# A change to a kernel

A Trainium2 kernel in Tile for eight cores. Each change is traced through the code before it is run; then its result is given, and at the end why.

## The inputs

From the reference program:

~~~python
kernel_name = 'mk_hybrid_d1_jaxref_r8_39ab5f'
~~~

The reference program's inputs, by name, type and shape, before any split over the cores:

~~~text
L0_attn_a_content: bfloat16 [4, 1024, 128]
L0_attn_a_Wq: bfloat16 [128, 128]
L0_attn_a_Wk: bfloat16 [128, 128]
L0_attn_a_Wv: bfloat16 [128, 128]
L0_attn_b_w_qkv: bfloat16 [384, 128]
L0_attn_b_w_out: bfloat16 [128, 128]
L0_attn_b_b_out: bfloat16 [128]
L0_ffn_router_w: bfloat16 [128, 8]
L0_ffn_expert_bias: bfloat16 [8]
L0_ffn_w1: bfloat16 [8, 128, 128]
L0_ffn_w2: bfloat16 [8, 128, 128]
L0_ffn_w3: bfloat16 [8, 128, 128]
L0_ffn_sw1: bfloat16 [128, 128]
L0_ffn_sw2: bfloat16 [128, 128]
L0_ffn_sw3: bfloat16 [128, 128]
~~~

## The kernel

This version passes the check below. Lines that stand in the diff are not repeated here, as marked.

~~~python
import math
import numpy as np
import concourse.bass as bass
import concourse.tile as tile
from concourse import mybir
F32 = mybir.dt.float32
BF16 = mybir.dt.bfloat16
I32 = mybir.dt.int32
U32 = mybir.dt.uint32
ALU = mybir.AluOpType
AF = mybir.ActivationFunctionType
AX = mybir.AxisListType
P = 128
H = 16
HD = 8
NE = 8
EPS = 1e-5
SCALE = HD ** -0.5
GROUPS = [list(range(8))]
def input_shard_spec():
    return {}
def _rope_table():
    inv = (1.0 / 10000.0 ** (np.arange(0, HD, 2, dtype=np.float32) / np.float32(HD))).astype(np.float32)
    t = np.arange(1024, dtype=np.float32)
    fr = t[:, None] * inv[None, :]
    c = np.cos(fr).T.astype(np.float32)
    s = np.sin(fr).T.astype(np.float32)
    cc = np.tile(np.concatenate([c, c], axis=0), (H, 1))
    ss = np.tile(np.concatenate([s, s], axis=0), (H, 1))
    return np.ascontiguousarray(np.stack([cc, ss], axis=1).reshape(P, 2, 2, 512).astype(np.float32))
def kernel(tc, ins, outs):
    nc = tc.nc
    out = outs[0]
    x_in = ins["L0_attn_a_content"].rearrange("b (h n) d -> b h n d", h=2)
    rtab = nc.inline_tensor(_rope_table())
    htab = nc.inline_tensor(np.repeat((np.arange(8) % 2).astype(np.float32), P).reshape(8, P, 1))
# ... lines 37 to 42 stand in the diff
        wk = st.enter_context(tc.sbuf_pool(name="wk", bufs=2))
        pp = st.enter_context(tc.sbuf_pool(name="pp", bufs=8))
        psS = st.enter_context(tc.psum_pool(name="psS", bufs=2))
        psY = st.enter_context(tc.psum_pool(name="psY", bufs=1))
        psH = st.enter_context(tc.psum_pool(name="psH", bufs=3))
        def mps(shape, dt=F32):
            return psH.tile(shape, dt, name="hps", tag="hps")
        def hps(shape, dt=F32):
            return psH.tile(shape, dt, name="hps", tag="hps")
        st.enter_context(tc.manual_schedule())
        ones = cp.tile([P, P], BF16, name="ones")
        ident = cp.tile([P, P], BF16, name="ident")
        identf = cp.tile([P, P], F32, name="identf")
        hmask = cp.tile([P, H, P], BF16, name="hmask")
        iota_e = cp.tile([P, NE], F32, name="iota_e")
        nc.gpsimd.memset(ones[:], 1.0)
        nc.gpsimd.affine_select(out=ident[:], in_=ones[:], pattern=[[-1, P]], compare_op=ALU.is_equal, fill=0.0, base=0, channel_multiplier=1)
        hone = cp.tile([P, H, 1], BF16, name="hone")
        nc.gpsimd.affine_select(out=hone[:], in_=ones[:, 0:H].rearrange("p (h o) -> p h o", o=1), pattern=[[-HD, H], [0, 1]], compare_op=ALU.is_ge, fill=0.0, base=0, channel_multiplier=1)
        nc.gpsimd.affine_select(out=hmask[:], in_=hone[:].broadcast_to([P, H, P]), pattern=[[HD, H], [0, P]], compare_op=ALU.is_ge, fill=0.0, base=HD - 1, channel_multiplier=-1)
        nc.gpsimd.iota(iota_e[:], pattern=[[1, NE]], base=0, channel_multiplier=0, allow_small_or_imprecise_dtypes=True)
        xn = cp.tile([P, 8, P], BF16, name="xn")
        wa = cp.tile([P, 3, P], BF16, name="wa")
        for j, n in ((1, "Wk"), (0, "Wq"), (2, "Wv")):
            nc.scalar.dma_start(out=wa[:, j, :], in_=ins["L0_attn_a_" + n][:, :])
        for b in (0, 2):
            nc.sync.dma_start(out=xn[:, b:b + 2, :], in_=x_in[bass.ds(batch, 1), bass.ds(half, 1), b * P:(b + 2) * P, :].rearrange("o q (b p) d -> p (o q b) d", p=P))
        nc.sync.dma_start(out=xn[:, 4:8, :], in_=x_in[bass.ds(batch, 1), bass.ds(1 - half, 1), :, :].rearrange("o q (b p) d -> p (o q b) d", p=P))
        flag = cp.tile([P, 1], F32, name="flag")
        nc.sync.dma_start(out=flag[:], in_=htab[bass.ds(pid, 1), :, :].rearrange("o p f -> (o p) f"))
        wq_raw = cp.tile([P, 4, P], BF16, name="wq_raw")
        nc.sync.dma_start(out=wq_raw[:, 0:3, :], in_=ins["L0_attn_b_w_qkv"].rearrange("(b e) d -> e b d", e=P))
        nc.sync.dma_start(out=wq_raw[:, 3, :], in_=ins["L0_attn_b_w_out"][:, :])
        rw = cp.tile([P, NE], BF16, name="rw")
        nc.sync.dma_start(out=rw[:], in_=ins["L0_ffn_router_w"][:, :])
        rwf = cp.tile([P, NE], F32, name="rwf")
        ebias = cp.tile([P, NE], F32, name="ebias")
        nc.gpsimd.dma_start(out=ebias[:], in_=ins["L0_ffn_expert_bias"].rearrange("(o e) -> o e", o=1).broadcast_to([P, NE]))
        bout = cp.tile([P, P], F32, name="bout")
        nc.gpsimd.dma_start(out=bout[:], in_=ins["L0_attn_b_b_out"].rearrange("(o e) -> o e", o=1).broadcast_to([P, P]))
        w1 = cp.tile([P, 9, P], BF16, name="w1")
        w3 = cp.tile([P, 9, P], BF16, name="w3")
        w2 = cp.tile([P, 9, P], BF16, name="w2")
        for t, r, sh in ((w1, "L0_ffn_w1", "L0_ffn_sw1"), (w3, "L0_ffn_w3", "L0_ffn_sw3"), (w2, "L0_ffn_w2", "L0_ffn_sw2")):
            nc.sync.dma_start(out=t[:, 8, :], in_=ins[sh][:, :])
            nc.sync.dma_start(out=t[:, 0:8, :], in_=ins[r].rearrange("e d h -> d e h"))
        rope = cp.tile([P, 2, 2, 512], F32, name="rope")
        nc.sync.dma_start(out=rope[:, :, 0, :], in_=rtab[:, :, bass.ds(half, 1), :].rearrange("p a o t -> p a (o t)"))
        nc.sync.dma_start(out=rope[:, :, 1, :], in_=rtab[:, :, bass.ds(1 - half, 1), :].rearrange("p a o t -> p a (o t)"))
        def rsqrt(mv, n):
# ... lines 93 to 121 stand in the diff
            v = cp.tile([P, n, H, HD + 1], BF16, name=name)
            nc.gpsimd.memset(v[:, :, :, HD:HD + 1], 1.0)
            return v
        def normalized(x, mv, r, n):
            res = []
            for b in range(n):
                xl = wk.tile([P, P], BF16, name="xl", tag="xl", bufs=6)
                normalize(xl[:], x[:, b, :], mv, r, b)
                res.append(xl)
            return res
        def transposed(dst, xls, eng):
            pt = mps([P, len(xls), P], BF16)
            for b, xl in enumerate(xls):
                nc.tensor.transpose(out=pt[:, b, :], in_=xl[:], identity=ident[:])
            copy(eng, dst, pt[:].rearrange("p b t -> p (b t)"))
        def copy(eng, o, i):
# ... lines 138 to 170 stand in the diff
            def mm(self, o, l, r):
                if self.t is None:
                    self.t = psY.tile([P, self.n, H, HD + 1], F32, name="y", tag="y")
                b, h, d = o
                nc.tensor.matmul(out=self.t[:, b, h, d], lhsT=l, rhs=r, start=self.first, stop=False, skip_group_check=True)
                self.first = False
        def attention(yb, y0, qm, n, keys, g0=None, opens=False, done=None, before=None):
            nq = n * P
            U = 1024 // nq
            every_d, ones_d, v_d = slice(0, HD + 1), slice(HD, HD + 1), slice(0, HD)
            def values(pt, pd, V, kblk, h0):
                for u in range(U):
                    h = h0 + u
                    for qb in range(n):
                        l = pt[:, u, qb * P:(qb + 1) * P]
                        if g0 is None or kblk is None or kblk < g0 + qb:
                            yb.mm((y0 + qb, h, every_d), l, V[:, h, :])
                        else:
                            yb.mm((y0 + qb, h, ones_d), l, V[:, h, HD:HD + 1])
                            if kblk == g0 + qb:
                                yb.mm((y0 + qb, h, v_d), pd[:, u, :], V[:, h, 0:HD])
            tiles = [(k, h0) for k in keys for h0 in range(0, H, U)]
# ... lines 193 to 220 stand in the diff
            nq = n * P
            mv, r = ln_stats(x, n)
# ... lines 223 to 237 stand in the diff
            g = wk.tile([P, n, NE], BF16, name="g", tag="g")
            mx = wk.tile([P, n], F32, name="mx", tag="mx")
            ex = wk.tile([P, n, NE], F32, name="ex", tag="ex")
            sm = wk.tile([P, n], F32, name="sm", tag="sm")
            sel = wk.tile([P, n, NE], F32, name="sel", tag="sel")
            t8 = wk.tile([P, n, 8], F32, name="t8", tag="t8")
# ... lines 244 to 269 stand in the diff
            h1, h3, tha = {}, {}, {}
            def up(w, es):
                t = hps([P, EG, nq])
                for k, e in enumerate(es):
                    nc.tensor.matmul(out=t[:, k, :], lhsT=w[:, e, :], rhs=xTh[:], start=True, stop=True, skip_group_check=True)
                return t
            def up1(i):
                if i == len(groups) - 1:
                    t = hps([P, 2, nq])
                    for j, w in ((0, w1), (1, w3)):
                        nc.tensor.matmul(out=t[:, j, :], lhsT=w[:, 8, :], rhs=xTh[:], start=True, stop=True, skip_group_check=True)
                    h1[i], h3[i] = t[:, 0:1, :], t[:, 1:2, :]
                else:
                    h1[i] = up(w1, groups[i])[:]
# ... lines 284 to 357 stand in the diff
        qma = [cp.tile([P, H, n * P], BF16, name=f"qma{c}") for c, (b0, n) in enumerate(CHK)]
        wT = cp.tile([P, 4, P], BF16, name="wT")
        wrot = cp.tile([P, 2, P], BF16, name="wrot")
        mv0 = cp.tile([P, 2, 2], F32, name="mv0")
        mv1 = cp.tile([P, 6, 2], F32, name="mv1")
        for b in range(2):
            bn(xn[:, b, :], mv0, b)
        r0 = rsqrt(mv0, 2)
        transposed(xaT[0][:], normalized(xn[:, 0:2, :], mv0, r0, 2), "act")
        def project(c):
            pk = hps([P, 2, 2 * P])
            nc.tensor.matmul(out=pk[:, 0, :], lhsT=wa[:, 1, :], rhs=xaT[c][:], start=True, stop=True, skip_group_check=True)
            if c < 2:
                nc.tensor.matmul(out=pk[:, 1, :], lhsT=wa[:, 0, :], rhs=xaT[c][:], start=True, stop=True, skip_group_check=True)
            return pk
        def values_a(c):
            pv = hps([P, 2, P])
            for b2 in range(2):
                nc.tensor.matmul(out=pv[:, b2, :], lhsT=xaT[c][:, b2 * P:(b2 + 1) * P], rhs=wa[:, 2, :], start=True, stop=True, skip_group_check=True)
# ... lines 377 to 431 stand in the diff
        qmb = [cp.tile([P, H, n * P], BF16, name=f"qmb{c}") for c, (b0, n) in enumerate(CHK)]
        every = [cp.tile([P, 8, n * P], BF16, name=f"every{c}") for c, (b0, n) in enumerate(CHK)]
        own_done, all_done = [False] * 3, [False] * 3
        def rotated(dst, xT, j, o, b0, n):
            nq = n * P
            pos = b0 * P
            pk = hps([P, 2, nq])
            nc.tensor.matmul(out=pk[:, 0, :], lhsT=wT[:, j, :], rhs=xT, start=True, stop=True, skip_group_check=True)
# ... lines 440 to 481 stand in the diff
            nc.gpsimd.tensor_tensor(out=x2[c][:], in0=x2[c][:], in1=bout[:].rearrange("p (o d) -> p o d", o=1).broadcast_to([P, n, P]), op=ALU.add)
        every2 = [cp.tile([P, 8, n, P], BF16, name=f"every2_{c}") for c, (b0, n) in enumerate(CHK)]
        def behind_b(yb, y0, c):
# ... lines 485 to 502 stand in the diff
                (recv,) = cc.sems
                cc.remote_dma_broadcast_einops(every2[c][:], xo[:], remote_sem=recv, repeat="R p b f -> S p R b f")
                cc.wait_inc(recv, 16, acquire=[every2[c][:]])
# ... lines 506 to 516 stand in the diff
            order = list(range(8))
# ... lines 518 to 529 stand in the diff
                need(all_done if o else own_done, kc)
                last = o == os[-1]
                attention(yb, y0, lambda: qmb[c], CHK[c][1], keys_b(kc, (o,)), opens=kw.get("opens", False) and o == os[0],
                          done=kw.get("done") if last else None)
        yb = YBank(3)
        part(yb, 0, 0, 0, opens=True)
        part(yb, 0, 0, 1)
        part(yb, 2, 1, 0)
        part(yb, 0, 0, 2, done=behind_b(yb, 0, 0))
        part(yb, 2, 1, 1)
        part(yb, 2, 1, 2, done=behind_b(yb, 2, 1))
        yb2 = YBank(1)
# ... lines 542 to 547 stand in the diff
~~~

## The check

Each version is built for the chip and then run in the instruction-level simulator with its race detector on. The run must end, and the outputs must be finite and agree with the reference within bounds. A version can fail by a data race, a semaphore race, a deadlock, NaN or inf, wrong values, a read of memory that it has not written, or a refusal by the build. The simulator fills memory that was never written with NaN and refuses most reads of bytes that still belong to an earlier tile. Tile gives a tile its slot at its first write; tiles of one tag take their slots in the order in which the code first writes them, while other ready work may be reordered; a deadlock over slots is found when the kernel is built.

## Change 1, to the kernel above

~~~diff
--- before.py
+++ after.py
@@ -37,6 +37,21 @@
     pid = nc.sync.partition_id()
     batch, half = pid // 2, pid % 2
     vpid = nc.vector.partition_id()
+    class Vec:
+        def __init__(self):
+            self.now, self.t = 0.0, 0.0
+        def __getattr__(self, name):
+            def call(**kw):
+                size = 1
+                for d in kw["out"].shape[1:]:
+                    size *= d
+                if name == "bn_stats":
+                    size = P
+                fast = name == "tensor_tensor" and size >= 1024 and kw["out"].dtype == BF16
+                self.t = max(self.t, self.now + 0.3) + 0.13 + size * (0.56e-3 if fast else 1.04e-3)
+                return getattr(nc.vector, name)(**kw)
+            return call
+    vec = Vec()
     from contextlib import ExitStack
     with ExitStack() as st:
         cp = st.enter_context(tc.sbuf_pool(name="cp", bufs=1))
@@ -93,29 +108,29 @@
             v = wk.tile([P, n], F32, name="rs_v", tag=f"rs_v{n}")
             y = wk.tile([P, n], F32, name="rs_y", tag=f"rs_y{n}")
             t = wk.tile([P, n], F32, name="rs_t", tag=f"rs_t{n}")
-            nc.vector.tensor_scalar(out=v[:], in0=mv[:, :, 1], scalar1=EPS, scalar2=None, op0=ALU.add)
-            nc.vector.tensor_scalar(out=y[:].bitcast(I32), in0=v[:].bitcast(I32), scalar1=1, scalar2=None, op0=ALU.logical_shift_right)
-            nc.vector.tensor_scalar(out=y[:].bitcast(I32), in0=y[:].bitcast(I32), scalar1=-1.0, scalar2=float(0x5F3759DF), op0=ALU.mult, op1=ALU.add)
+            vec.tensor_scalar(out=v[:], in0=mv[:, :, 1], scalar1=EPS, scalar2=None, op0=ALU.add)
+            vec.tensor_scalar(out=y[:].bitcast(I32), in0=v[:].bitcast(I32), scalar1=1, scalar2=None, op0=ALU.logical_shift_right)
+            vec.tensor_scalar(out=y[:].bitcast(I32), in0=y[:].bitcast(I32), scalar1=-1.0, scalar2=float(0x5F3759DF), op0=ALU.mult, op1=ALU.add)
             for _ in range(2):
-                nc.vector.tensor_tensor(out=t[:], in0=y[:], in1=y[:], op=ALU.mult)
-                nc.vector.scalar_tensor_tensor(out=t[:], in0=t[:], scalar=-0.5, in1=v[:], op0=ALU.mult, op1=ALU.mult)
-                nc.vector.scalar_tensor_tensor(out=y[:], in0=t[:], scalar=1.5, in1=y[:], op0=ALU.add, op1=ALU.mult)
+                vec.tensor_tensor(out=t[:], in0=y[:], in1=y[:], op=ALU.mult)
+                vec.scalar_tensor_tensor(out=t[:], in0=t[:], scalar=-0.5, in1=v[:], op0=ALU.mult, op1=ALU.mult)
+                vec.scalar_tensor_tensor(out=y[:], in0=t[:], scalar=1.5, in1=y[:], op0=ALU.add, op1=ALU.mult)
             return y
         def bn(x, mv, b):
             st6 = wk.tile([P, 6], F32, name="st6", tag="st6", bufs=4)
-            nc.vector.bn_stats(out=st6[:], in_=x)
-            nc.vector.bn_aggr(out=mv[:, b, :], in_=st6[:])
+            vec.bn_stats(out=st6[:], in_=x)
+            vec.bn_aggr(out=mv[:, b, :], in_=st6[:])
         def ln_stats(x, n):
             mv = wk.tile([P, n, 2], F32, name="mv", tag=f"mv_{n}")
             for b in range(n):
                 bn(x[:, b, :], mv, b)
             return mv, rsqrt(mv, n)
         def normalize(dst, x, mv, r, b):
-            nc.vector.tensor_scalar(out=dst, in0=x, scalar1=mv[:, b, 0:1], scalar2=r[:, b:b + 1], op0=ALU.subtract, op1=ALU.mult)
+            vec.tensor_scalar(out=dst, in0=x, scalar1=mv[:, b, 0:1], scalar2=r[:, b:b + 1], op0=ALU.subtract, op1=ALU.mult)
         def q_masks(qm, qsb, n, h0, step):
             hs = slice(h0, h0 + step)
             for b in range(n):
-                nc.vector.tensor_tensor(out=qm[:, hs, b * P:(b + 1) * P],
+                vec.tensor_tensor(out=qm[:, hs, b * P:(b + 1) * P],
                                         in0=qsb[:, b * P:(b + 1) * P].rearrange("p (o t) -> p o t", o=1).broadcast_to([P, step, P]),
                                         in1=hmask[:, hs, :], op=ALU.mult)
         def new_v(name, n):
@@ -138,33 +153,41 @@
             if eng == "act":
                 nc.scalar.activation(out=o, in_=i, func=AF.Copy)
             else:
-                nc.vector.tensor_copy(out=o, in_=i)
+                vec.tensor_copy(out=o, in_=i)
         CHK = [(0, 2), (2, 1), (3, 1)]
         running = []
         pending = []
-        now = [0]
-        last_done = [-9]
+        held = []
+        ticks = [0]
+        y_free = [0.0]
+        NEXT = -1.0
+        DVE = -2.0
         def advance(item):
             try:
-                item[1] = next(item[0]) or 1
+                w = next(item[0])
+                item[1] = vec.now + 0.01 if w == NEXT else vec.t if w == DVE else w
             except StopIteration:
                 running.remove(item)
         def start(gen):
-            item = [gen, 0]
+            item = [gen, 0.0]
             running.append(item)
             advance(item)
-        def tick():
-            now[0] += 1
-            while pending and pending[0][0] <= now[0]:
+        def beside():
+            for item in list(running):
+                if item[1] <= vec.now + 0.15:
+                    advance(item)
+        def act_time(us):
+            vec.now += us
+        def idle():
+            flush_exp()
+            while pending:
                 pending.pop(0)[1]()
-            for item in list(running):
-                item[1] -= 1
-                if item[1] <= 0:
-                    advance(item)
-        def drain(gen=None):
-            while any(gen is None or i[0] is gen for i in running):
-                for item in list(running):
-                    advance(item)
+            item = min(running, key=lambda i: i[1])
+            vec.now = max(vec.now, item[1])
+            advance(item)
+        def flush_exp():
+            while held:
+                held.pop(0)()
         class YBank:
             def __init__(self, n):
                 self.n, self.t, self.first = n, None, True
@@ -193,28 +216,37 @@
             for i, ((kT, V, kblk), h0) in enumerate(tiles):
                 if before:
                     before(i)
+                ticks[0] += 1
+                kt, qt = kT(), qm()
                 s = psS.tile([P, U, nq], F32, name="s", tag="s")
                 for u in range(U):
-                    nc.tensor.matmul(out=s[:, u, :], lhsT=kT(), rhs=qm()[:, h0 + u, :], start=True, stop=True, skip_group_check=True)
-                pt = pp.tile([P, U, nq], BF16, name="pt", tag="pt")
-                nc.scalar.activation(out=pt[:], in_=s[:], func=AF.Exp, scale=SCALE)
-                pd = None
-                if g0 is not None and kblk is not None and g0 <= kblk < g0 + n:
-                    pd = pp.tile([P, U, P], BF16, name="pd", tag="pd", bufs=4)
-                    q0 = (kblk - g0) * P
-                    nc.gpsimd.affine_select(out=pd[:], in_=pt[:, :, q0:q0 + P], pattern=[[0, U], [1, P]], compare_op=ALU.is_ge,
-                                            fill=0.0, base=0, channel_multiplier=-1)
-                def emit(a=(pt, pd, V, kblk, h0), last=(i == len(tiles) - 1)):
-                    values(a[0], a[1], a[2](), a[3], a[4])
-                    if last and done:
-                        start(done)
-                        last_done[0] = now[0]
-                pending.append([max(now[0] + 3, last_done[0] + 2 if opens and i == 0 else 0), emit])
-                tick()
+                    nc.tensor.matmul(out=s[:, u, :], lhsT=kt, rhs=qt[:, h0 + u, :], start=True, stop=True, skip_group_check=True)
+                flush_exp()
+                diag = g0 is not None and kblk is not None and g0 <= kblk < g0 + n
+                def exp(s=s, V=V, kblk=kblk, h0=h0, diag=diag, last=(i == len(tiles) - 1), first=(i == 0)):
+                    pt = pp.tile([P, U, nq], BF16, name="pt", tag="pt")
+                    nc.scalar.activation(out=pt[:], in_=s[:], func=AF.Exp, scale=SCALE)
+                    act_time(0.904)
+                    pd = None
+                    if diag:
+                        pd = pp.tile([P, U, P], BF16, name="pd", tag="pd", bufs=4)
+                        q0 = (kblk - g0) * P
+                        nc.gpsimd.affine_select(out=pd[:], in_=pt[:, :, q0:q0 + P], pattern=[[0, U], [1, P]], compare_op=ALU.is_ge,
+                                                fill=0.0, base=0, channel_multiplier=-1)
+                    def emit():
+                        values(pt, pd, V(), kblk, h0)
+                        if last and done:
+                            start(done)
+                            y_free[0] = vec.t
+                    pending.append([ticks[0] + (2 if diag else 0), emit, opens and first])
+                held.append(exp)
+                while pending and pending[0][0] < ticks[0] and not (pending[0][2] and y_free[0] > vec.now + 0.2 and len(pending) < 6):
+                    pending.pop(0)[1]()
+                beside()
         def attn_norm(y, n, dst):
             rc = wk.tile([P, n, H, 1], F32, name="rc", tag=f"rc{n}")
-            nc.vector.reciprocal(out=rc[:], in_=y[:, :, :, HD:HD + 1])
-            nc.vector.tensor_tensor(out=dst.rearrange("p q (h d) -> p (q h) d", h=H),
+            vec.reciprocal(out=rc[:], in_=y[:, :, :, HD:HD + 1])
+            vec.tensor_tensor(out=dst.rearrange("p q (h d) -> p (q h) d", h=H),
                                     in0=y[:, :, :, 0:HD].rearrange("p q h d -> p (q h) d"),
                                     in1=rc[:].rearrange("p q h o -> p (q h) o").broadcast_to([P, n * H, HD]), op=ALU.mult)
         def ffn(x, xo, n, tail=False):
@@ -223,15 +255,15 @@
             xf = wk.tile([P, n, P], F32, name="xf", tag="xf")
             for b in range(n):
                 normalize(xf[:, b, :], x[:, b, :], mv, r, b)
-            yield 3 + n
+            yield DVE
             pt = mps([P, n, P])
             for b in range(n):
                 nc.tensor.transpose(out=pt[:, b, :], in_=xf[:, b, :], identity=identf[:])
             xTf = wk.tile([P, n, P], F32, name="xTf", tag="xTf")
             xTh = wk.tile([P, nq], BF16, name="xTh", tag="xTh")
-            nc.vector.tensor_copy(out=xTf[:], in_=pt[:])
+            vec.tensor_copy(out=xTf[:], in_=pt[:])
             copy("act" if tail else "dve", xTh[:], pt[:].rearrange("p b t -> p (b t)"))
-            yield 2
+            yield DVE
             pl = mps([P, n, NE])
             for b in range(n):
                 nc.tensor.matmul(out=pl[:, b, :], lhsT=xTf[:, b, :], rhs=rwf[:], start=True, stop=True, skip_group_check=True)
@@ -244,26 +276,28 @@
             i8 = wk.tile([P, n, 8], U32, name="i8", tag="i8")
             eq = wk.tile([P, n, 2, NE], F32, name="eq", tag="eq")
             mk = wk.tile([P, n, NE], F32, name="mk", tag="mk")
-            nc.vector.tensor_reduce(out=mx[:], in_=pl[:], axis=AX.X, op=ALU.max, negate=True)
-            def router():
+            vec.tensor_reduce(out=mx[:], in_=pl[:], axis=AX.X, op=ALU.max, negate=True)
+            def router_exp():
                 for b in range(n):
                     nc.scalar.activation(out=ex[:, b, :], in_=pl[:, b, :], func=AF.Exp, bias=mx[:, b:b + 1], accum_out=sm[:, b:b + 1])
-                nc.vector.reciprocal(out=sm[:], in_=sm[:])
+                    act_time(0.25)
+            def router():
+                vec.reciprocal(out=sm[:], in_=sm[:])
                 for b in range(n):
-                    nc.vector.scalar_tensor_tensor(out=sel[:, b, :], in0=ex[:, b, :], scalar=sm[:, b:b + 1], in1=ebias[:], op0=ALU.mult, op1=ALU.add)
+                    vec.scalar_tensor_tensor(out=sel[:, b, :], in0=ex[:, b, :], scalar=sm[:, b:b + 1], in1=ebias[:], op0=ALU.mult, op1=ALU.add)
             def top2():
                 for b in range(n):
-                    nc.vector.max(out=t8[:, b, :], in_=sel[:, b, :])
+                    vec.max(out=t8[:, b, :], in_=sel[:, b, :])
                 for b in range(n):
-                    nc.vector.tensor_scalar(out=ex[:, b, :], in0=ex[:, b, :], scalar1=sm[:, b:b + 1], scalar2=None, op0=ALU.mult)
+                    vec.tensor_scalar(out=ex[:, b, :], in0=ex[:, b, :], scalar1=sm[:, b:b + 1], scalar2=None, op0=ALU.mult)
                 for b in range(n):
-                    nc.vector.max_index(out=i8[:, b, :], in_max=t8[:, b, :], in_values=sel[:, b, :])
+                    vec.max_index(out=i8[:, b, :], in_max=t8[:, b, :], in_values=sel[:, b, :])
             def gates():
                 for b in range(n):
-                    nc.vector.tensor_tensor(out=eq[:, b, :, :], in0=i8[:, b, 0:2].rearrange("p (k o) -> p k o", o=1).broadcast_to([P, 2, NE]),
+                    vec.tensor_tensor(out=eq[:, b, :, :], in0=i8[:, b, 0:2].rearrange("p (k o) -> p k o", o=1).broadcast_to([P, 2, NE]),
                                             in1=iota_e[:].rearrange("p (o e) -> p o e", o=1).broadcast_to([P, 2, NE]), op=ALU.is_equal)
-                nc.vector.tensor_tensor(out=mk[:], in0=eq[:, :, 0, :], in1=eq[:, :, 1, :], op=ALU.add)
-                nc.vector.tensor_tensor(out=g[:], in0=ex[:], in1=mk[:], op=ALU.mult)
+                vec.tensor_tensor(out=mk[:], in0=eq[:, :, 0, :], in1=eq[:, :, 1, :], op=ALU.add)
+                vec.tensor_tensor(out=g[:], in0=ex[:], in1=mk[:], op=ALU.mult)
             hh = wk.tile([P, 9, nq], BF16, name="hh", tag="hh")
             EG = 4 // n
             groups = [list(range(i, i + EG)) for i in range(0, 8, EG)] + [[8]]
@@ -284,74 +318,70 @@
                 ne = len(groups[i])
                 th = wk.tile([P, ne, nq], F32, name="th", tag="th", bufs=3)
                 nc.scalar.activation(out=th[:], in_=h1[i], func=AF.Tanh, scale=0.5)
+                act_time(0.05 + ne * nq * 0.84e-3)
                 tha[i] = th
             def up3(i):
                 if i not in h3:
                     h3[i] = up(w3, groups[i])[:]
             def first(i):
                 a = wk.tile([P, len(groups[i]), nq], F32, name="a", tag="a", bufs=3)
-                nc.vector.scalar_tensor_tensor(out=a[:], in0=tha[i][:], scalar=1.0, in1=h1[i], op0=ALU.add, op1=ALU.mult)
+                vec.scalar_tensor_tensor(out=a[:], in0=tha[i][:], scalar=1.0, in1=h1[i], op0=ALU.add, op1=ALU.mult)
                 tha[i] = a
             def second(i):
                 e0, ne = groups[i][0], len(groups[i])
-                nc.vector.tensor_tensor(out=hh[:, e0:e0 + ne, :], in0=tha[i][:], in1=h3[i], op=ALU.mult)
+                vec.tensor_tensor(out=hh[:, e0:e0 + ne, :], in0=tha[i][:], in1=h3[i], op=ALU.mult)
             def gate(i):
                 gp = hps([P, EG, n, P])
                 for k, e in enumerate(groups[i]):
                     for b in range(n):
                         nc.tensor.matmul(out=gp[:, k, b, :], lhsT=g[:, b, e:e + 1].broadcast_to([P, P]), rhs=ident[:], start=True, stop=True, skip_group_check=True)
                 hs = hh[:, groups[i][0]:groups[i][0] + EG, :]
-                nc.vector.tensor_tensor(out=hs, in0=hs, in1=gp[:].rearrange("p k b t -> p k (b t)"), op=ALU.mult)
+                vec.tensor_tensor(out=hs, in0=hs, in1=gp[:].rearrange("p k b t -> p k (b t)"), op=ALU.mult)
             up1(0)
             up3(0)
+            router_exp()
+            first(0)
+            second(0)
             router()
-            first(0)
+            yield DVE
             top2()
-            second(0)
+            up1(1)
+            up3(1)
+            first(1)
             gates()
-            yield 2
+            second(1)
             if n == 1:
-                up1(1)
-                up3(1)
-                first(1)
-                second(1)
-                yield 1
                 up1(2)
+                yield DVE
+                gate(0)
                 first(2)
                 second(2)
-                yield 2
+                gate(1)
+            else:
+                yield DVE
+                up1(2)
+                up3(2)
                 gate(0)
-                gate(1)
-                yield 3
-            else:
-                up1(1)
-                up3(1)
-                up1(2)
-                first(1)
-                second(1)
                 first(2)
-                yield 4
-                up3(2)
                 second(2)
+                yield DVE
                 up1(3)
                 up3(3)
+                gate(1)
                 first(3)
                 second(3)
-                yield 4
+                yield DVE
                 up1(4)
-                gate(0)
-                gate(1)
+                gate(2)
                 first(4)
                 second(4)
-                yield 3
-                gate(2)
                 gate(3)
-                yield 3
+            yield DVE
             py = mps([P, n, P])
             for b in range(n):
                 for i, e in enumerate([8, 0, 1, 2, 3, 4, 5, 6, 7]):
                     nc.tensor.matmul(out=py[:, b, :], lhsT=hh[:, e, b * P:(b + 1) * P], rhs=w2[:, e, :], start=(i == 0), stop=(i == 8), skip_group_check=True)
-            nc.vector.tensor_tensor(out=xo[:], in0=py[:], in1=x[:], op=ALU.add)
+            vec.tensor_tensor(out=xo[:], in0=py[:], in1=x[:], op=ALU.add)
         xaT = [cp.tile([P, 2 * P], BF16, name=f"xaT{c}") for c in range(4)]
         ka = [cp.tile([P, 2 * P], BF16, name=f"ka{c}") for c in range(4)]
         va = [new_v(f"va{c}", 2) for c in range(4)]
@@ -377,55 +407,60 @@
             dst = va[c][:, :, :, 0:HD].rearrange("p b h d -> p (b h) d")
             src = pv[:].rearrange("p b (h d) -> p (b h) d", h=H)
             if c < 2:
-                nc.vector.tensor_copy(out=dst, in_=src)
+                vec.tensor_copy(out=dst, in_=src)
             else:
-                nc.vector.tensor_scalar(out=dst, in0=src, scalar1=flag[:, 0:1], scalar2=None, op0=ALU.mult)
+                vec.tensor_scalar(out=dst, in0=src, scalar1=flag[:, 0:1], scalar2=None, op0=ALU.mult)
         for b in range(2):
             bn(xn[:, 2 + b, :], mv1, b)
         pk = project(0)
         qsb0 = cp.tile([P, 2 * P], BF16, name="qsb0")
-        nc.vector.tensor_copy(out=qsb0[:], in_=pk[:, 1, :])
+        vec.tensor_copy(out=qsb0[:], in_=pk[:, 1, :])
         nc.scalar.activation(out=ka[0][:], in_=pk[:, 0, :], func=AF.Copy)
         def before_a(i):
             if i < 4:
                 q_masks(qma[0], qsb0, 2, 4 * i, 4)
+        a_done, qa_done = [True, False, False, False], [True, False, False]
         def opening():
             values_a(0)
             for b in range(2, 6):
                 bn(xn[:, 2 + b, :], mv1, b)
             r1 = rsqrt(mv1, 6)
             xl = normalized(xn[:, 2:4, :], mv1[:, 0:2, :], r1[:, 0:2], 2)
-            yield 4
+            yield DVE
             transposed(xaT[1][:], xl, "dve")
-            yield 2
+            yield DVE
             pk = project(1)
-            nc.vector.tensor_copy(out=ka[1][:], in_=pk[:, 0, :])
+            vec.tensor_copy(out=ka[1][:], in_=pk[:, 0, :])
             qsb = cp.tile([P, 2 * P], BF16, name="qsb1")
-            nc.vector.tensor_copy(out=qsb[:], in_=pk[:, 1, :])
+            vec.tensor_copy(out=qsb[:], in_=pk[:, 1, :])
             values_a(1)
+            a_done[1] = True
             for c in (2, 3):
                 xl = normalized(xn[:, 2 * c:2 * c + 2, :], mv1[:, 2 * c - 2:2 * c, :], r1[:, 2 * c - 2:2 * c], 2)
-                yield 2
+                yield DVE
                 transposed(xaT[c][:], xl, "dve")
-                yield 2
+                yield DVE
                 pk = project(c)
-                nc.vector.tensor_copy(out=ka[c][:], in_=pk[:, 0, :])
+                vec.tensor_copy(out=ka[c][:], in_=pk[:, 0, :])
                 values_a(c)
+                a_done[c] = True
             for b in range(2):
+                yield DVE
                 q_masks(qma[1 + b], qsb[:, b * P:(b + 1) * P], 1, 0, 16)
+                qa_done[1 + b] = True
             nc.gpsimd.tensor_copy(out=identf[:], in_=ident[:])
             nc.gpsimd.tensor_copy(out=rwf[:], in_=rw[:])
             nc.gpsimd.tensor_scalar(out=w2[:], in0=w2[:], scalar1=0.5, scalar2=None, op0=ALU.mult)
-            yield 2
+            yield DVE
             pw = mps([P, 4, P], BF16)
             for j in range(4):
                 nc.tensor.transpose(out=pw[:, j, :], in_=wq_raw[:, j, :], identity=ident[:])
-            nc.vector.tensor_copy(out=wT[:], in_=pw[:])
+            vec.tensor_copy(out=wT[:], in_=pw[:])
             for j in range(2):
                 src = wT[:, j, :].rearrange("p (h a i) -> p h a i", h=H, a=2)
                 dst = wrot[:, j, :].rearrange("p (h a i) -> p h a i", h=H, a=2)
-                nc.vector.tensor_scalar(out=dst[:, :, 0, :], in0=src[:, :, 1, :], scalar1=-1.0, scalar2=None, op0=ALU.mult)
-                nc.vector.tensor_copy(out=dst[:, :, 1, :], in_=src[:, :, 0, :])
+                vec.tensor_scalar(out=dst[:, :, 0, :], in0=src[:, :, 1, :], scalar1=-1.0, scalar2=None, op0=ALU.mult)
+                vec.tensor_copy(out=dst[:, :, 1, :], in_=src[:, :, 0, :])
         x2 = [cp.tile([P, n, P], F32, name=f"x2_{c}") for c, (b0, n) in enumerate(CHK)]
         kb_t = [[cp.tile([P, n * P], BF16, name=f"kb{o}{c}") for c, (b0, n) in enumerate(CHK)] for o in range(2)]
         vb_t = [[new_v(f"vb{o}{c}", n) for c, (b0, n) in enumerate(CHK)] for o in range(2)]
@@ -440,42 +475,43 @@
             nc.tensor.matmul(out=pk[:, 1, :], lhsT=wrot[:, j, :], rhs=xT, start=True, stop=True, skip_group_check=True)
             t1 = wk.tile([P, nq], F32, name="t1", tag="t1")
             t2 = wk.tile([P, nq], F32, name="t2", tag="t2")
-            nc.vector.tensor_tensor(out=t1[:], in0=pk[:, 0, :], in1=rope[:, 0, o, pos:pos + nq], op=ALU.mult)
-            nc.vector.tensor_tensor(out=t2[:], in0=pk[:, 1, :], in1=rope[:, 1, o, pos:pos + nq], op=ALU.mult)
-            nc.vector.tensor_tensor(out=dst, in0=t1[:], in1=t2[:], op=ALU.add)
+            vec.tensor_tensor(out=t1[:], in0=pk[:, 0, :], in1=rope[:, 0, o, pos:pos + nq], op=ALU.mult)
+            vec.tensor_tensor(out=t2[:], in0=pk[:, 1, :], in1=rope[:, 1, o, pos:pos + nq], op=ALU.mult)
+            vec.tensor_tensor(out=dst, in0=t1[:], in1=t2[:], op=ALU.add)
         def values_b(xT, o, c, n):
             pv = hps([P, n, P])
             for b2 in range(n):
                 nc.tensor.matmul(out=pv[:, b2, :], lhsT=xT[:, b2 * P:(b2 + 1) * P], rhs=wT[:, 2, :], start=True, stop=True, skip_group_check=True)
-            nc.vector.tensor_copy(out=vb_t[o][c][:, :, :, 0:HD].rearrange("p b h d -> p (b h) d"), in_=pv[:].rearrange("p b (h d) -> p (b h) d", h=H))
+            vec.tensor_copy(out=vb_t[o][c][:, :, :, 0:HD].rearrange("p b h d -> p (b h) d"), in_=pv[:].rearrange("p b (h d) -> p (b h) d", h=H))
         def behind_a(yb, c):
             b0, n = CHK[c]
             at = wk.tile([P, n, P], F32, name="at", tag="at")
             attn_norm(yb.t, n, at[:])
             x1 = wk.tile([P, n, P], F32, name="x1", tag="x1")
-            nc.vector.tensor_tensor(out=x1[:], in0=at[:], in1=xn[:, b0:b0 + n, :], op=ALU.add)
+            vec.tensor_tensor(out=x1[:], in0=at[:], in1=xn[:, b0:b0 + n, :], op=ALU.add)
             yield from ffn(x1, x2[c], n)
             mv, r = ln_stats(x2[c], n)
             xls = normalized(x2[c], mv, r, n)
-            yield 4
+            yield DVE
             xbT = cp.tile([P, n * P], BF16, name=f"xbT{c}")
             transposed(xbT[:], xls, "dve")
             with tc.collective(replica_groups=GROUPS, shared_outs=[every[c][:]], sems=1) as cc:
                 (recv,) = cc.sems
                 cc.remote_dma_broadcast_einops(every[c][:], xbT[:], remote_sem=recv, repeat="R p f -> S p R f")
                 cc.wait_inc(recv, 16, acquire=[every[c][:]])
-            yield 2
+            landed = vec.t + 4.0
+            yield DVE
             rotated(kb_t[0][c][:], xbT[:], 1, 0, b0, n)
             qsb = wk.tile([P, n * P], BF16, name="qsb", tag="qsb")
             rotated(qsb[:], xbT[:], 0, 0, b0, n)
             values_b(xbT, 0, c, n)
-            yield 2
+            yield DVE
             q_masks(qmb[c], qsb, n, 0, 16)
             own_done[c] = True
-            yield 1
+            yield max(vec.t, landed)
             xoT = cp.tile([P, n * P], BF16, name=f"xoT{c}")
-            nc.vector.tensor_copy(out=xoT[:], in_=every[c][:].rearrange("p (a b) t -> p a b t", b=2)[:, bass.ds(vpid // 2, 1), bass.ds(1 - vpid % 2, 1), :].rearrange("p a b t -> p (a b t)"))
-            yield 2
+            vec.tensor_copy(out=xoT[:], in_=every[c][:].rearrange("p (a b) t -> p a b t", b=2)[:, bass.ds(vpid // 2, 1), bass.ds(1 - vpid % 2, 1), :].rearrange("p a b t -> p (a b t)"))
+            yield DVE
             rotated(kb_t[1][c][:], xoT[:], 1, 1, b0, n)
             values_b(xoT, 1, c, n)
             all_done[c] = True
@@ -485,18 +521,18 @@
             b0, n = CHK[c]
             at = wk.tile([P, n, P], BF16, name="atb", tag="atb")
             attn_norm(yb.t[:, y0:y0 + n], n, at[:])
-            yield 2
+            yield DVE
             pt = mps([P, n, P], BF16)
             for b in range(n):
                 nc.tensor.transpose(out=pt[:, b, :], in_=at[:, b, :], identity=ident[:])
             oT = wk.tile([P, n, P], BF16, name="oT", tag="oT")
-            nc.vector.tensor_copy(out=oT[:], in_=pt[:])
-            yield 1
+            vec.tensor_copy(out=oT[:], in_=pt[:])
+            yield DVE
             po = mps([P, n, P])
             x3 = wk.tile([P, n, P], F32, name="x3", tag="x3")
             for b in range(n):
                 nc.tensor.matmul(out=po[:, b, :], lhsT=oT[:, b, :], rhs=wT[:, 3, :], start=True, stop=True, skip_group_check=True)
-            nc.vector.tensor_tensor(out=x3[:], in0=po[:], in1=x2[c][:], op=ALU.add)
+            vec.tensor_tensor(out=x3[:], in0=po[:], in1=x2[c][:], op=ALU.add)
             xo = cp.tile([P, n, P], BF16, name=f"xo{c}")
             yield from ffn(x3, xo, n, tail=(c == 2))
             with tc.collective(replica_groups=GROUPS, shared_outs=[every2[c][:]], sems=1) as cc:
@@ -506,11 +542,16 @@
             rows = out.rearrange("b n d -> (b n) d").rearrange("(r k p) d -> k p r d", r=8, p=P)
             for b in range(n):
                 nc.sync.dma_start(out=rows[b0 + b], in_=every2[c][:, :, b, :])
+        def need(flags, c, res=None):
+            while not flags[c]:
+                idle()
+            return res
         def key_a(k):
-            return (lambda: ka[k // 2][:, (k % 2) * P:(k % 2 + 1) * P], lambda: va[k // 2][:, k % 2, :, :], k if k < 4 else None)
+            return (lambda: need(a_done, k // 2, ka[k // 2][:, (k % 2) * P:(k % 2 + 1) * P]), lambda: va[k // 2][:, k % 2, :, :], k if k < 4 else None)
         def keys_b(c, os=(0, 1)):
             return [(lambda o=o, b=b: kb_t[o][c][:, b * P:(b + 1) * P], lambda o=o, b=b: vb_t[o][c][:, b, :, :], None)
                     for o in os for b in range(CHK[c][1])]
+        vec.now = vec.t
         start(opening())
         for c, (b0, n) in enumerate(CHK):
             yb = YBank(n)
@@ -518,12 +559,8 @@
             if c:
                 order.remove(b0)
                 order.insert(0, b0)
-            attention(yb, 0, lambda c=c: qma[c], n, [key_a(k) for k in order], g0=b0, opens=True,
+            attention(yb, 0, lambda c=c: need(qa_done, c, qma[c]), n, [key_a(k) for k in order], g0=b0, opens=True,
                       done=behind_a(yb, c), before=before_a if c == 0 else None)
-        def need(flags, c):
-            while not flags[c]:
-                for item in list(running):
-                    advance(item)
         def part(yb, y0, c, kc, os=(0, 1), **kw):
             need(own_done, c)
             for o in os:
@@ -542,6 +579,5 @@
         part(yb2, 0, 2, 0, opens=True)
         part(yb2, 0, 2, 1)
         part(yb2, 0, 2, 2, done=behind_b(yb2, 0, 2))
-        while pending:
-            pending.pop(0)[1]()
-        drain()
+        while held or pending or running:
+            idle() if running else (flush_exp(), [p[1]() for p in [pending.pop(0)]])
~~~

### Trace

1. The hunks, in order.
   - `Vec` wraps `nc.vector` and keeps two Python clocks, `now` and `t`.
   - `rsqrt`, `bn`, `normalize`, `q_masks` and `copy` go through `vec`.
   - `tick`/`drain` become `beside`, `idle` and `flush_exp`; exps wait in `held`.
   - `attention` writes `s` (psS, 2), then emits the previous tile's exp (`pt` 8, `pd` 4) and gives its PV matmuls a new delay.
   - `ffn` splits off `router_exp` and reorders up/gate/first/second (tag `hps`, 3; `th`, `a`, 3).
   - `opening` gains `a_done` and `qa_done`, with a yield before each late `q_masks`.
   - `behind_a` and `behind_b` yield on DVE time; the `every[c]` read is delayed by `landed`.
   - `need` moves and returns a value; the final loop changes.

2. Wrapper legality. Every rewritten call passes `out=` by keyword, including `max`, `max_index`, `bn_stats` and `reciprocal`. `kw["out"].shape` is an AP's shape. `dtype` is read only for `tensor_tensor` of size 1024 or more. The operands are unchanged and stay on VectorE, so nothing new touches PSUM from GpSimd. `now` and `t` are instance attributes, so `__getattr__` is not reached for them.

3. Can the deferred exp starve psS of slots? Tile 0: matmul s0, nothing held, exp0 held. Tile 1: matmul s1 in the second slot, `flush_exp()` emits exp0, exp1 held. Tile 2: matmul s2 needs s0's slot, released by exp0, which is already emitted. The last tile's exp remains in `held`; the next attention's first tile, `idle`, or the last loop flushes it. `need` runs inside `kt, qt = kT(), qm()`, before the new `s` exists, so its flush is also in order. Closed.

4. Do `pt` and `pd` fit? An exp flushed at tick t gets key t, or t+2 if diagonal, and leaves when key < ticks. In chunk 0 keys 0 and 1 give 8 diagonal tiles (U = 4). After tick t's pops the live ones were appended at t-2, t-1 and t; the flush at t+1 adds a fourth, and `pd` has 4. The opening hold is limited by `len(pending) < 6`, so at most about six `pt` live against 8. Chunks 1 and 2 have U = 8, hence only two diagonal tiles. The counts fit.

5. psY has one slot. Can a new bank's first matmul precede the old bank's readers? `pending` is FIFO. The previous attention's last `emit` calls `start(done)`, which emits `attn_norm` before the first yield, and the `opens` entry lies behind it. `idle` pops in the same order. Closed.

6. `hps`, n = 1: groups [0..3], [4..7], [8]. `pl`, h1(0) and h3(0) fill three slots; `router_exp`, then `first(0)` and `second(0)`, release them. h1(1) and h3(1) are consumed by `first(1)` and `second(1)`. `up1(2)` then takes one slot and is held over `yield DVE`; its readers `first(2)` and `second(2)` come later. Suppose another generator B enters its first segment meanwhile: `pl`, h1(0), then `up3(0)` wants a fourth slot. The scalar engine can still run tanh(0) and `router_exp`, since `mx` was emitted earlier, and that frees `pl`. No cycle.

7. `hps`, n = 2: after a yield, `up1(2)`, `up3(2)` and `gate(0)` want three slots together, and on VectorE the gate multiply stands before `first(2)` and `second(2)`. With a fourth slot held by an n = 1 generator, this would lock. Do the two meet? Stages of `behind_b(0)` after its start: oT, x3/head, copies, first segment, top2, gate(0), gate(1): the three-slot stages are 6 and 7. The n = 1 hold starts at its stage 5. `behind_b(1)` starts after parts (1,1) and (1,2), each 2 keys × 2 tiles, so 8 ticks later. By then the first has passed about four stages; with alternation it reaches 7 before the second reaches 5. In pass A, chunk 1 has 16 tiles, about 14.5 µs of `now`, while `behind_a(0)` needs roughly 10 µs of modelled DVE time to reach gate(0). No meeting on these counts. These Python clocks are fixed when the program is written, so the interleaving does not vary at run time.

8. Two n = 1 generators each holding one slot leave one: `gate(0)` takes it and the multiply releases it. `mps` users copy out before yielding. No third concurrent holder appears, since `part(yb, 0, 0, 2)` waits for `all_done[2]` before `behind_b(0)` can start.

9. wk tags with two slots (`x1`, `hh`, `g`, `ex`) live over yields. Would three ffn calls overlap? `behind_a` starts are about 16 tiles apart, and one n = 2 ffn is about 14 µs, so the first ends before the third. `behind_b(2)` starts 16 tiles after `behind_b(1)` and 24 after `behind_b(0)`, whose work plus the other's share is about 22 µs; the third's `x3` comes two stages after its start. Narrow, but in order.

10. Reads before writes. `identf`, `rwf` and scaled `w2` are emitted in `opening` after the last late `q_masks`, without a flag. `behind_a(0)` reads `identf` after its first ffn yield. Keys 6 and 7 require `a_done[3]`, leaving 8 tiles, about 7.2 µs, against two yields whose masks cost about 1.3 µs each (2048 bf16). So the GpSimd copies are emitted first. `wT` comes one yield later and, outside `opening`, is first read in `rotated`, after the whole ffn. `qma[1]` and `qma[2]` are guarded by `qa_done`, `ka` and `va` by `a_done`; the flags are set after their writers.

11. Can `need` spin or `min(running)` be empty? `idle` flushes `held` and `pending` first, which starts the `behind_a` that will set the flag. For `a_done`, `opening` is running. The final loop handles empty `running` by flushing, then popping; after the flush `pending` is nonempty. No failure.

12. FFN data: n = 1 gates 0 and 1 cover experts 0–7; n = 2 gates 0–3 likewise; group [8] is ungated. All `second` calls precede `py`. `gates()` precedes every `gate`. `router_exp` writes `ex` and `sm` before `router` reads them. The collectives keep their waits; `landed` delays only emission of the read.

13. Weighing. No certain fault was found. The riskiest access is the n = 2 trio `up1`, `up3`, `gate` in `hps` beside an n = 1 tile held over a yield; it closes through the spacing of the starts, counted from `act_time(0.904)` and the stage order. Slot deadlock is the remaining risk, as the spacing rests on estimated clocks. The forecast is a pass.

Verdict before the run: it passes the check (chance of passing: 70 in 100).

### Result

The version passed the check.

## Why change 1 passed

A near version read memory that it had not written, or went out of bounds:

~~~text
concourse.bass_interp.WorkerFailure: Worker process crashed during simulation: 1 (exit code 1), 2 (exit code 1), 3 (exit code 1), 4 (exit code 1), 5 (exit code 1), 6 (exit code 1), 7 (exit code 1), 8 (exit code 1)
Worker 1 raised RuntimeError: Attempt to read data for sbuf tensor ka1_168 (id: 29) accessed memory that's uninitialized
(The other workers' errors are in this exception's `raised`, and on stderr.)
~~~

From that version to this one:

~~~diff
--- before.py
+++ after.py
@@ -218,7 +218,8 @@
                     before(i)
                 ticks[0] += 1
+                kt, qt = kT(), qm()
                 s = psS.tile([P, U, nq], F32, name="s", tag="s")
                 for u in range(U):
-                    nc.tensor.matmul(out=s[:, u, :], lhsT=kT(), rhs=qm()[:, h0 + u, :], start=True, stop=True, skip_group_check=True)
+                    nc.tensor.matmul(out=s[:, u, :], lhsT=kt, rhs=qt[:, h0 + u, :], start=True, stop=True, skip_group_check=True)
                 flush_exp()
                 diag = g0 is not None and kblk is not None and g0 <= kblk < g0 + n
@@ -419,4 +420,5 @@
             if i < 4:
                 q_masks(qma[0], qsb0, 2, 4 * i, 4)
+        a_done, qa_done = [True, False, False, False], [True, False, False]
         def opening():
             values_a(0)
@@ -433,4 +435,5 @@
             vec.tensor_copy(out=qsb[:], in_=pk[:, 1, :])
             values_a(1)
+            a_done[1] = True
             for c in (2, 3):
                 xl = normalized(xn[:, 2 * c:2 * c + 2, :], mv1[:, 2 * c - 2:2 * c, :], r1[:, 2 * c - 2:2 * c], 2)
@@ -441,6 +444,9 @@
                 vec.tensor_copy(out=ka[c][:], in_=pk[:, 0, :])
                 values_a(c)
+                a_done[c] = True
             for b in range(2):
+                yield DVE
                 q_masks(qma[1 + b], qsb[:, b * P:(b + 1) * P], 1, 0, 16)
+                qa_done[1 + b] = True
             nc.gpsimd.tensor_copy(out=identf[:], in_=ident[:])
             nc.gpsimd.tensor_copy(out=rwf[:], in_=rw[:])
@@ -537,6 +543,10 @@
             for b in range(n):
                 nc.sync.dma_start(out=rows[b0 + b], in_=every2[c][:, :, b, :])
+        def need(flags, c, res=None):
+            while not flags[c]:
+                idle()
+            return res
         def key_a(k):
-            return (lambda: ka[k // 2][:, (k % 2) * P:(k % 2 + 1) * P], lambda: va[k // 2][:, k % 2, :, :], k if k < 4 else None)
+            return (lambda: need(a_done, k // 2, ka[k // 2][:, (k % 2) * P:(k % 2 + 1) * P]), lambda: va[k // 2][:, k % 2, :, :], k if k < 4 else None)
         def keys_b(c, os=(0, 1)):
             return [(lambda o=o, b=b: kb_t[o][c][:, b * P:(b + 1) * P], lambda o=o, b=b: vb_t[o][c][:, b, :, :], None)
@@ -550,9 +560,6 @@
                 order.remove(b0)
                 order.insert(0, b0)
-            attention(yb, 0, lambda c=c: qma[c], n, [key_a(k) for k in order], g0=b0, opens=True,
+            attention(yb, 0, lambda c=c: need(qa_done, c, qma[c]), n, [key_a(k) for k in order], g0=b0, opens=True,
                       done=behind_a(yb, c), before=before_a if c == 0 else None)
-        def need(flags, c):
-            while not flags[c]:
-                idle()
         def part(yb, y0, c, kc, os=(0, 1), **kw):
             need(own_done, c)
~~~

The easiest place to break is the order in which the code issues `ka[1]`'s writer and reader. In chunk 0, U = 4, so key 2 first reads `ka[1]` at tile index 8.

On the new clocks, `opening` reaches its first yield about 4.0 µs after the start. The four `before_a` calls add about 5.3 µs of VectorE time. The copy to `xaT[1]` then ends near 9.7 µs, and only after that is `project(1)` issued. Before tile 8, seven exps have been counted: 7 × 0.904 = 6.3 µs. Clocks alone therefore issue the matmul before `vec.tensor_copy(out=ka[1][:], in_=pk[:, 0, :])`.

The near version did that, and its message names `ka1_168` as uninitialized. Tile orders accesses by the traced code, so a read traced before its writer gets no wait for it.

Here `kt, qt = kT(), qm()` runs before `s` is first written. `need(a_done, k // 2, ...)` calls `idle()` until `a_done[1] = True`, which stands after the writers of `ka[1]` and `va[1]`. `qa_done` guards `qma[1]` and `qma[2]` likewise; their failure without it is not run alone. The earlier kernel's `yield 4` and `yield 2` tick counts protected the same read.

The rule comes from the message and Tile's tracking of the code.

On a chip. No chip run of this version is shown, and a pass in the simulator leaves that open.

The trace in hindsight. The forecast was right. Step 10 decided it: "`ka` and `va` by `a_done`; the flags are set after their writers". That wording is loose for index 0, whose flags start as True: `ka[0]` and `va[0]` are written before the first tile is issued, and `before_a` writes `qma[0]` ahead of each tile that first reads it. Step 10 did not compute that the clocks alone would be late (about 9.7 against 6.3 µs). Step 13 ranks the `hps` trio as riskiest; the near run shows the `ka[1]` order breaking when unguarded. Steps 7 and 9 rest on estimates ("roughly 10 µs", "about four stages", "about 22 µs" against 24 × 0.904 = 21.7). The pass settles that no slot deadlock arose in this schedule, though not that those estimates are exact.

To carry over. When producers and consumers are interleaved by estimated clocks in Python, check that each producer is issued before its consumer, for example forced by a flag set after the write. Tile cannot wait for a writer that the code issues later.
